# A change to a kernel

A Trainium2 kernel in raw Bass. Each change is traced through the code before it is run; then its result is given, and at the end why.

## The inputs

From the reference program:

~~~python
kernel_name = 'mk_xattn_ffn_d4_seqx_r8_657b22'
~~~

The reference program's inputs, by name, type and shape:

~~~text
x: float32 [4, 512, 128]
ctx_1024: float32 [4, 77, 128]
mask_BxS2_bk0: bool [4, 77]
mask_1x1xSxS2_fk1: float32 [1, 1, 512, 77]
L0_xattn_kv_gate: float32 []
L0_xattn_gamma_media: float32 [128]
L0_xattn_beta_media: float32 [128]
L0_xattn_gamma_lat: float32 [128]
L0_xattn_beta_lat: float32 [128]
L0_xattn_Wq: float32 [128, 512]
L0_xattn_Wk: float32 [128, 512]
L0_xattn_Wv: float32 [128, 512]
L0_xattn_Wout: float32 [512, 128]
L0_ffn_w_gate_w: float32 [128, 8]
L0_ffn_w_gate_b: float32 [8]
L0_ffn_W1: float32 [8, 128, 32]
L0_ffn_b1: float32 [8, 32]
L0_ffn_W2: float32 [8, 32, 128]
L0_ffn_b2: float32 [8, 128]
L1_xattn_Wq: float32 [128, 128]
L1_xattn_bq: float32 [128]
L1_xattn_Wk: float32 [128, 128]
L1_xattn_bk: float32 [128]
L1_xattn_Wv: float32 [128, 128]
L1_xattn_bv: float32 [128]
L1_xattn_Wo: float32 [128, 128]
L1_xattn_bo: float32 [128]
L1_ffn_w12: float32 [8, 256, 128]
L1_ffn_w3: float32 [8, 128, 128]
L1_ffn_shared_w1: float32 [512, 128]
L1_ffn_shared_w2: float32 [512, 128]
L1_ffn_shared_w3: float32 [128, 512]
L1_ffn_router_w: float32 [8, 128]
L1_ffn_expert_bias: float32 [8]
L2_xattn_Wq: float32 [128, 128]
L2_xattn_Wk: float32 [128, 128]
L2_xattn_Wv: float32 [128, 128]
L2_xattn_Wo: float32 [128, 128]
L2_ffn_gate_w: float32 [8, 128]
L2_ffn_gate_b: float32 [8]
L2_ffn_w1: float32 [8, 256, 128]
L2_ffn_b1: float32 [8, 256]
L2_ffn_w3: float32 [8, 256, 128]
L2_ffn_b3: float32 [8, 256]
L2_ffn_w2: float32 [8, 128, 128]
L2_ffn_b2: float32 [8, 128]
L2_ffn_sw1: float32 [256, 128]
L2_ffn_sb1: float32 [256]
L2_ffn_sw3: float32 [256, 128]
L2_ffn_sb3: float32 [256]
L2_ffn_sw2: float32 [128, 128]
L2_ffn_sb2: float32 [128]
L3_xattn_ln_gamma: float32 [128]
L3_xattn_ln_beta: float32 [128]
L3_xattn_w_q: float32 [128, 1024]
L3_xattn_w_kv: float32 [128, 2048]
L3_xattn_w_out: float32 [1024, 128]
L3_xattn_b_out: float32 [128]
L3_xattn_gate: float32 [1]
L3_ffn_router_w: float32 [16, 128]
L3_ffn_router_b: float32 [16]
L3_ffn_expert_w: float32 [16, 128, 128]
~~~

## The kernel

This version passes the check below. Parts that the changes do not touch are left out, as marked.

~~~python
from contextlib import ExitStack
import concourse.bass as bass
from concourse import mybir
ALU = mybir.AluOpType
ACT = mybir.ActivationFunctionType
AX = mybir.AxisListType.X
F32 = mybir.dt.float32
BF16 = mybir.dt.bfloat16
I32 = mybir.dt.int32
B = 4
S = 512
QT = S // 128
D = 128
KC = 77
KA = B * KC
BANK = 512
ROWS = 81
LN_EPS = 1e-5
NEG = -1e9
NEG_INF = -1e30
KEEP = S // 2
BITS = 31
UNROLL = 4
COLS = {}
# ... lines 25 to 29 left out
NCOLS = _at
ROWC = {}
# ... lines 32 to 35 left out
NROWC = _at
FW = {"f0": 8 + 256, "f1": 8 + 1024 + 2048, "f2": 8 + 9 * 512, "f3": 16 + 2048}
FOFF = {"f0": 0, "f1": FW["f0"], "f2": FW["f0"] + FW["f1"], "f3": FW["f0"] + FW["f1"] + FW["f2"]}
NFW = sum(FW.values())
STAGES_PER_BATCH = 3
STAGE = -(-NFW // (B * STAGES_PER_BATCH))
PW = {}
# ... lines 43 to 47 left out
NPW = _at
def build(nc, A, out, STAGES=8):
    with ExitStack() as ctx:
        def sb(name, shape, dt=F32):
            return ctx.enter_context(nc.sbuf_tensor(name, shape, dt))
        def sem(name):
            return ctx.enter_context(nc.semaphore(name))
        def sems(prefix, names):
            return {n: sem(prefix + n) for n in names.split()}
# ... lines 57 to 90 left out
        nm = sb("nm", [128, QT, ROWS + 15], BF16)
        nmT = sb("nmT", [ROWS, S], BF16)
        mx = sb("mx", [128, QT, 16])
        mr1 = sb("mr1", [128, QT, 16])
# ... lines 95 to 100 left out
        ps = ctx.enter_context(nc.psum_tensor("ps", [128, 8 * BANK], F32))
        def bank(i, n=BANK, rows=128, off=0):
            return ps[0:rows, i * BANK + off:i * BANK + off + n]
        def col(name, i=0):
            return cols[:, COLS[name][0] + i:COLS[name][0] + i + 1]
        def rowv(name):
            return rowc[:, ROWC[name][0]:ROWC[name][0] + ROWC[name][1]]
        def pwv(name):
            return pw[:, PW[name][0]:PW[name][0] + PW[name][1]]
# ... lines 110 to 112 left out
        MX = work[:, 2560:3072].bitcast(BF16).rearrange("p (h k) -> p h k", h=2)
# ... lines 114 to 145 left out
        N = sems("n_", "st var ep rstd xn tp xt xh xl st2 var2 ep2 rstd2 xn2")
        R = sems("p_", "gld gp gh gl mp mh ml vp ve vh vc vm")
        ATT = "mxp mx sT ex pl pv rc on"
        Z = sems("z_", "nmc nm nmt nmT atp at op")
        done = sem("done")
        L = [sems(f"a{i}_", ATT + (" res" if i % 2 else "")) for i in range(4)]
# ... lines 152 to 156 left out
        DIM = [64, 8, 8, 64]
        NH = [8, 16, 16, 16]
        WV = [512, 128, 128, 1024]
        GB = [sum(NH[:l]) // 4 for l in range(4)]
        HB = [sum(NH[:l]) for l in range(4)]
        CB = [sum(B * NH[k] * DIM[k] // 128 for k in range(l)) for l in range(4)]
        VB = [sum(B * ((w + 511) // 512) for w in WV[:l]) for l in range(4)]
        SC = [0.125, 8 ** -0.5, 8 ** -0.5, 0.125]
        def norm_of(i, b):
            return {"n": B * i + b, "n2": (B if i == 6 else 0) + b, "b": b, "i": i, "double": i in (0, 6),
                    "gamma": {0: "gamma_lat", 6: "ln_gamma"}.get(i), "beta": {0: "beta_lat", 6: "ln_beta"}.get(i)}
        def batches(eng, i, body):
            with eng.Fori(0, B - 1) as b:
                body(b, norm_of(i, b), norm_of(i, b + 1))
            body(B - 1, norm_of(i, B - 1), None if i in (1, len(order) - 1) else norm_of(i + 1, 0))
# ... lines 172 to 188 left out
        def dve_scale(dve, m, second=False):
            rs, out_, n = (N["rstd2"], N["xn2"], m["n2"]) if second else (N["rstd"], N["xn"], m["n"])
            dve.wait_ge(rs, n + 1)
            if not second and not (isinstance(m["n"], int) and m["n"] == 0):
                dve.wait_ge(N["tp"], m["n"])
            src = xn[:, :, :] if second else x[:, m["b"], :, :]
            for j in range(QT):
                last = nc.vector.tensor_scalar(xn[:, j, :], src[:, j, :], mv[:, j, 0:1], rstd[:, j:j + 1],
                                               ALU.subtract, ALU.mult)
            last.then_inc(out_, 1)
        def dve_norm(dve, m):
            dve_stats(dve, m)
            dve_scale(dve, m)
            if m["double"]:
                dve_stats(dve, m, True)
                dve_scale(dve, m, True)
        def pool_rstd(pool, m, second=False):
            var, ep, rs, n = (N["var2"], N["ep2"], N["rstd2"], m["n2"]) if second else (N["var"], N["ep"], N["rstd"], m["n"])
            pool.wait_ge(var, n + 1)
            nc.gpsimd.tensor_tensor(veps[:], mv[:, :, 1], epst[:], ALU.add).then_inc(ep, 1)
            pool.wait_ge(ep, n + 1)
            nc.gpsimd.tensor_tensor(rstd[:], veps[:], mhalf[:], ALU.pow).then_inc(rs, 1)
        def pool_low(pool, m):
            pool.wait_ge(N["xh"], m["n"] + 1)
            nc.gpsimd.tensor_tensor(xl[:, m["b"], :], xt[:], xh[:, m["b"], :], ALU.subtract).then_inc(N["xl"], 1)
        def pool_norm(pool, m):
            pool_rstd(pool, m)
            if m["double"]:
                pool_rstd(pool, m, True)
            pool_low(pool, m)
        def pe_norm(pe, m):
            pe.wait_ge(N["xn2"] if m["double"] else N["xn"], (m["n2"] if m["double"] else m["n"]) + 1)
            for j in range(QT):
                last = nc.tensor.transpose(bank(7, 128, off=128 * j), xn[:, j, :], identf[:])
            last.then_inc(N["tp"], 1)
        def act_norm(act, m):
            act.wait_ge(N["tp"], m["n"] + 1)
            if not (isinstance(m["n"], int) and m["n"] == 0):
                act.wait_ge(N["xl"], m["n"])
            if m["gamma"]:
                nc.scalar.activation(xt[:], bank(7), ACT.Identity, bias=col(m["beta"]), scale=col(m["gamma"])).then_inc(N["xt"], 1)
            else:
                nc.scalar.activation(xt[:], bank(7), ACT.Copy).then_inc(N["xt"], 1)
            act.wait_ge(N["xt"], m["n"] + 1)
            nc.scalar.activation(xh[:, m["b"], :], xt[:], ACT.Copy).then_inc(N["xh"], 1)
        def keys_parts(l):
            return (ch, cl) if l else (cxh, cxl)
        cxh = sb("cxh", [128, KA], BF16)
        cxl = sb("cxl", [128, KA], BF16)
        def v_steps(l):
            w = NH[l] * DIM[l]
            for b in range(B):
                for c in range(0, w, 512):
                    n = min(512, w - c)
                    hh = n // DIM[l]
                    d1 = DIM[l] + 1
                    o = (b * NH[l] + c // DIM[l]) * d1
                    yield b, c, n, [v[0:KC, o:o + hh * d1].rearrange("p (h d) -> p h d", d=d1)[:, :, 0:DIM[l]] for v in (Vh, Vl)]
        def sp_prep(sp, l):
            if l:
                sp.wait_ge(Z["atp"], CB[l])
            sp.dma_start(gw[0:DIM[l], :, 0:NH[l], :], A[f"g{l}"]).then_inc(R["gld"], 16)
        def pe_prep(pe, l):
            kh, kl = keys_parts(l)
            pe.wait_ge(R["gld"], 16 * (l + 1))
            J = DIM[l]
            if l == 1:
# ... lines 256 to 259 left out
                last.then_inc(m1["up"], 1)
            for g in range(NH[l] // 4):
                if g >= 2:
                    pe.wait_ge(R["gh"], GB[l] + g - 1)
# ... lines 264 to 269 left out
            if l == 0:
                pe.wait_ge(c0["xl"], 1)
            for h in range(NH[l]):
                if h % 4 == 0:
                    pe.wait_ge(R["gh"], GB[l] + h // 4 + 1)
# ... lines 275 to 307 left out
        def act_prep(act, l):
            if l == 1:
                act.wait_ge(m1["up"], 1)
                nc.scalar.activation(uws, bank(7, 32), ACT.Copy, scale=SC[1]).then_inc(m1["us"], 1)
            for g in range(NH[l] // 4):
                act.wait_ge(R["gp"], GB[l] + g + 1)
                o = bank(g % 2)
# ... lines 315 to 320 left out
            if l == 1:
                act.wait_ge(m1["us"], 1)
            for h in range(NH[l]):
                act.wait_ge(R["mp"], HB[l] + h + 1)
                o = bank(2 + h % 2, KA)
# ... lines 326 to 341 left out
            if l != 1:
                act.wait_ge(R["vm"], l + 1)
                for n, (b, c, w, dst) in enumerate(v_steps(l)):
                    act.wait_ge(R["vp"], VB[l] + n + 1)
                    src = bank(5 + n % 2, w, KC).rearrange("p (h d) -> p h d", d=DIM[l])
                    nc.scalar.activation(dst[0], src, ACT.Copy).then_inc(R["vh"], 1)
        def dve_prep(dve, l):
            for g in range(NH[l] // 4):
                dve.wait_ge(R["gh"], GB[l] + g + 1)
                o = Gl[:, 4 * g:4 * g + 4, :].rearrange("p h d -> p (h d)")
                nc.vector.scalar_tensor_tensor(o, bank(g % 2), SC[l], Gh[:, 4 * g:4 * g + 4, :].rearrange("p h d -> p (h d)"),
                                               ALU.mult, ALU.subtract).then_inc(R["gl"], 1)
            for h in range(NH[l]):
                dve.wait_ge(R["mh"], HB[l] + h + 1)
                nc.vector.tensor_tensor(Ml[:, h, :], bank(2 + h % 2, KA), Mh[:, h, :], ALU.subtract).then_inc(R["ml"], 1)
            dve.wait_ge(R["vm"], l + 1)
            for n, (b, c, w, dst) in enumerate(v_steps(l)):
                src = bank(5 + n % 2, w, KC).rearrange("p (h d) -> p h d", d=DIM[l])
                dve.wait_ge(R["vh"], VB[l] - (VB[1 + 1] - VB[1] if l > 1 else 0) + n + 1)
                nc.vector.tensor_tensor(dst[1], src, dst[0], ALU.subtract).then_inc(R["ve"], 1)
        def pool_prep(pool, l):
            if l:
                pool.wait_ge(L[l - 1]["pv"], B * (16 if l > 1 else 8 * 5))
            nc.gpsimd.memset(Vl[:], 0.0)
            nc.gpsimd.memset(Vh[:], 1.0).then_inc(R["vm"], 1)
# ... lines 367 to 383 left out
            vf = full[0][0:KC, :].rearrange("p (h d) -> p h d", d=8)
            vh, vl_ = [v[0:KC, 0:B * 16 * 9].rearrange("p (h d) -> p h d", d=9)[:, :, 0:8] for v in (Vh, Vl)]
            nc.gpsimd.tensor_copy(vh, vf).then_inc(R["vc"], 1)
            pool.wait_ge(R["vc"], 3)
            nc.gpsimd.tensor_tensor(vl_, vf, vh, ALU.subtract).then_inc(R["ve"], B)
            pool.wait_ge(m1["bqf"], 1)
            for b in range(B):
                last = nc.gpsimd.tensor_tensor(bqm[:, b, :, :], bqf[:, b * KC:(b + 1) * KC].unsqueeze(1).to_broadcast([16, 16, KC]),
                                               delta[:, :].unsqueeze(2).to_broadcast([16, 16, KC]), ALU.mult)
            last.then_inc(m1["chain"], 1)
            pool.wait_ge(m1["in_"], 16)
            n = 1
            nc.gpsimd.tensor_scalar(negm, negm, NEG, 1.0, ALU.mult, ALU.mult).then_inc(m1["chain"], 1)
            src = negm
            for i in range(3):
                n += 1
                pool.wait_ge(m1["chain"], n)
                nc.gpsimd.tensor_copy(mpart[i], src).then_inc(m1["chain"], 1)
                if i < 2:
                    n += 1
                    pool.wait_ge(m1["chain"], n)
                    nc.gpsimd.tensor_tensor(mres, src, mpart[i], ALU.subtract).then_inc(m1["chain"], 1)
                    src = mres
        GROUPS = [(0, 6), (6, 6), (12, 4)]
        def vslice(l, b, h):
            d1 = DIM[l] + 1
            return [v[0:KC, bass.ds((b * 16 + h) * d1, d1)] for v in (Vh, Vl)]
        MAX_STEPS = {8: (0, 1), 9: (2, 3), 10: (4, 5), 11: (6, 7), 12: (8,), 13: (9,), 14: (10,), 15: (11,)}
        def pe_max(pe, l, b, j):
            s = L[l]
            q, g = divmod(j, 3)
            h0, n = GROUPS[g]
            if j == 0:
                pe.wait_ge(N["xh"], s["first"] + b + 1)
            if j >= 2:
                pe.wait_ge(s["mx"], b * 12 + j - 1)
            xq = xh[:, b, 128 * q:128 * q + 128]
            o = bank(j % 2, n * KC).rearrange("p (h k) -> p h k", h=n)
            last = nc.tensor.matmul(o, xq, Mh[:, h0:h0 + n, bass.ds(b * KC, KC)], start=True, stop=l != 1)
            if l == 1:
                nc.tensor.matmul(o, ones[0:16, 0:128], bqm[:, b, h0:h0 + n, :], start=False, stop=False)
                for i in range(3):
                    last = nc.tensor.matmul(o, mpart[i][:, 128 * q:128 * q + 128],
                                            identb[0:KC, 0:KC].unsqueeze(1).to_broadcast([KC, n, KC]),
                                            start=False, stop=i == 2)
            last.then_inc(s["mxp"], 1)
        def dve_max(dve, l, b, j):
            s = L[l]
            q, g = divmod(j, 3)
            h0, n = GROUPS[g]
            dve.wait_ge(s["mxp"], b * 12 + j + 1)
            nc.vector.tensor_reduce(mx[:, q, h0:h0 + n], bank(j % 2, n * KC).rearrange("p (h k) -> p h k", h=n),
                                    AX, ALU.max).then_inc(s["mx"], 1)
        def ahead(m, nx):
            return nx is not None and nx["i"] == m["i"]
        def pe_scores(pe, l, b, h):
            s = L[l]
            if h >= 3:
                pe.wait_ge(m1["sm"] if l == 1 else s["ex"], b * 16 + h - 2)
            o = bank(2 + h % 3, S, KC)
            mh, ml = Mh[:, h, bass.ds(b * KC, KC)], Ml[:, h, bass.ds(b * KC, KC)]
            nc.tensor.matmul(o, mh, xh[:, b, :], start=True, stop=False)
            nc.tensor.matmul(o, mh, xl[:, b, :], start=False, stop=False)
            nc.tensor.matmul(o, ml, xh[:, b, :], start=False, stop=False)
            nc.tensor.matmul(o, sel0[:, h:h + 1].to_broadcast([ROWS, KC]), nmT[:], start=False, stop=True).then_inc(s["sT"], 1)
        def pe_begin(pe, l, b):
            pe_shift(pe, L[l], b)
            pe.wait_ge(N["xl"], L[l]["first"] + b + 1)
            for h in range(3):
                pe_scores(pe, l, b, h)
        def pe_attn(pe, l, b, m, nx):
            s = L[l]
            def values(h):
                pe.wait_ge(s["pl"], b * 16 + h + 1)
                d1 = DIM[l] + 1
                vh, vl_ = vslice(l, b, h)
                for q in range(QT):
                    if l == 3:
                        if h >= 2 and q == 0:
                            pe.wait_ge(s["on"], b * 16 + h - 1)
                        o = bank(5 + h % 2, d1, off=q * d1)
                    else:
                        o = bank(5 + q // 2, d1, off=(q % 2) * 16 * d1 + h * d1)
                    ph, pl = Ph[h % 3][0:KC, 128 * q:128 * q + 128], Pl[h % 3][0:KC, 128 * q:128 * q + 128]
                    nc.tensor.matmul(o, ph, vh, start=True, stop=False)
                    nc.tensor.matmul(o, ph, vl_, start=False, stop=False)
                    last = nc.tensor.matmul(o, pl, vh, start=False, stop=True)
                last.then_inc(s["pv"], 1)
            for h in range(16):
                if h < 13:
                    pe_scores(pe, l, b, h + 3)
                if ahead(m, nx):
                    for j in MAX_STEPS.get(h, ()):
                        pe_max(pe, l, nx["b"], j)
                values(h)
                if h == 5 and nx:
                    pe_norm(pe, nx)
            if nx:
                pe.wait_ge(N["xt"], nx["n"] + 1)
            if ahead(m, nx):
                pe.wait_ge(m1["sm"] if l == 1 else s["ex"], b * 16 + 16)
                pe_begin(pe, l, nx["b"])
            pe_out(pe, s, b, NH[l] * DIM[l] // 128, f"wo{l}", 16 if l == 3 else 2)
        def pe_shift(pe, s, b):
            pe.wait_ge(Z["nm"], s["zb"] + b + 1)
            o = bank(0, 256).bitcast(BF16)
            for q in range(QT):
                last = nc.tensor.transpose(o[0:ROWS, 128 * q:128 * q + 128], nm[:, q, 0:ROWS], identb[:])
            last.then_inc(Z["nmt"], 1)
            pe.wait_ge(Z["nmT"], s["zb"] + b + 1)
        def pe_out(pe, s, b, nchunk, wo, n_on):
            pe.wait_ge(s["on"], b * n_on + n_on)
            for c in range(nchunk):
                if c >= 2:
                    pe.wait_ge(Z["at"], s["cb"] + b * nchunk + c - 1)
                for q in range(QT):
                    last = nc.tensor.transpose(bank(c % 2, 128, off=128 * q), attn[:, q, 128 * c:128 * c + 128], identf[:])
                last.then_inc(Z["atp"], 1)
                if c:
                    pe_out_chunk(pe, s, b, c - 1, nchunk, wo)
            pe_out_chunk(pe, s, b, nchunk - 1, nchunk, wo)
        def pe_out_chunk(pe, s, b, c, nchunk, wo):
            pe.wait_ge(Z["at"], s["cb"] + b * nchunk + c + 1)
            for q in range(QT):
                last = nc.tensor.matmul(bank(7, 128, off=128 * q), aT[:, c % 2, 128 * q:128 * q + 128],
                                        pwv(wo)[:, 128 * c:128 * c + 128], start=(c == 0 and q == 0),
                                        stop=(c == nchunk - 1), skip_group_check=True)
            last.then_inc(Z["op"], 1)
        def act_out(act, s, b, nchunk):
            for c in range(nchunk):
                act.wait_ge(Z["atp"], s["cb"] + b * nchunk + c + 1)
                if c >= 2:
                    act.wait_ge(Z["op"], s["cb"] + b * nchunk + c - 1)
                nc.scalar.activation(aT[:, c % 2, :], bank(c % 2), ACT.Copy).then_inc(Z["at"], 1)
        def act_exp(act, s, n0, n, rows, bias=None, src=None):
            src = bank(3 + n % 2, S, rows) if src is None else src
            kw = {} if bias is None else {"bias": bias}
            if n >= 3:
                act.wait_ge(s["pv"], n0 + n - 2)
            nc.scalar.activation(Ph[n % 3][0:rows, :], src, ACT.Exp, **kw)
            if n >= 2:
                act.wait_ge(s["pl"], n0 + n - 1)
            nc.scalar.activation(Pf[n % 2][0:rows, :], src, ACT.Exp, **kw).then_inc(s["ex"], 1)
        def pool_attn(pool, l, b, m, nx):
            for h in range(16):
                pool_parts(pool, L[l], b * 16, h, KC)
                if h == 0 and nx:
                    pool_rstd(pool, nx)
                if h == 2 and nx and nx["double"]:
                    pool_rstd(pool, nx, True)
                if h == 10 and nx:
                    pool_low(pool, nx)
        def pool_parts(pool, s, n0, n, rows):
            pool.wait_ge(s["ex"], n0 + n + 1)
            nc.gpsimd.tensor_tensor(Pl[n % 3][0:rows, :], Pf[n % 2][0:rows, :], Ph[n % 3][0:rows, :],
                                    ALU.subtract).then_inc(s["pl"], 1)
        def act_attn(act, l, b, m, nx):
            s = L[l]
            if l == 1:
                nc.scalar.activation(bqb, bqT[:, b, :], ACT.Copy).then_inc(m1["bqb"], 1)
            if l == 1:
                act.wait_ge(m1["bqb"], b + 1)
            for h in range(16):
                if l == 1:
                    act.wait_ge(m1["sm"], b * 16 + h + 1)
                    act_exp(act, s, b * 16, h, KC, bqb[:, h:h + 1], masked[h % 3])
                else:
                    act.wait_ge(s["sT"], b * 16 + h + 1)
                    act_exp(act, s, b * 16, h, KC, src=bank(2 + h % 3, S, KC))
                if h == 7 and nx:
                    act_norm(act, nx)
            if ahead(m, nx):
                act_shift(act, s, nx["b"])
            act_out(act, s, b, NH[l] * DIM[l] // 128)
        def act_shift(act, s, b):
            act.wait_ge(Z["nmt"], s["zb"] + b + 1)
            nc.scalar.activation(nmT[:], bank(0, 256).bitcast(BF16)[0:ROWS, :], ACT.Copy).then_inc(Z["nmT"], 1)
        def dve_shift(dve, s, b, H, steps):
            dve.wait_ge(s["mx"], b * steps + steps)
            nc.vector.tensor_copy(nm[:, :, 0:H], mx[:, :, 0:H]).then_inc(Z["nmc"], 1)
            dve.wait_ge(Z["nmc"], (s["zb"] + b) * 4 + 1)
            nc.vector.tensor_tensor(mr1[:, :, 0:H], mx[:, :, 0:H], nm[:, :, 0:H], ALU.subtract).then_inc(Z["nmc"], 1)
            dve.wait_ge(Z["nmc"], (s["zb"] + b) * 4 + 2)
            nc.vector.tensor_copy(nm[:, :, 32:32 + H], mr1[:, :, 0:H]).then_inc(Z["nmc"], 1)
            dve.wait_ge(Z["nmc"], (s["zb"] + b) * 4 + 3)
            nc.vector.tensor_tensor(mr2[:, :, 0:H], mr1[:, :, 0:H], nm[:, :, 32:32 + H], ALU.subtract).then_inc(Z["nmc"], 1)
            dve.wait_ge(Z["nmc"], (s["zb"] + b) * 4 + 4)
            nc.vector.tensor_copy(nm[:, :, 64:64 + H], mr2[:, :, 0:H]).then_inc(Z["nm"], 1)
        def dve_attn(dve, l, b, m, nx):
            s = L[l]
            if nx:
                dve_stats(dve, nx)
            if l == 3:
                for h in range(16):
                    if ahead(m, nx):
                        for j in MAX_STEPS.get(h, ()):
                            dve_max(dve, l, nx["b"], j)
                        if h == 15:
                            dve_shift(dve, s, nx["b"], 16, 12)
                    dve_head(dve, s, b, h, 16, 1)
                    if h == 1 and nx:
                        dve_scale(dve, nx)
                        if nx["double"]:
                            dve_stats(dve, nx, True)
                    if h == 3 and nx and nx["double"]:
                        dve_scale(dve, nx, True)
            elif l == 1:
                def add_mask(h):
                    dve.wait_ge(s["sT"], b * 16 + h + 1)
                    if h >= 3:
                        dve.wait_ge(s["ex"], b * 16 + h - 2)
                    nc.vector.tensor_tensor(masked[h % 3], bank(2 + h % 3, S, KC), negm, ALU.add).then_inc(m1["sm"], 1)
                add_mask(0)
                add_mask(1)
                for h in range(16):
                    if h < 14:
                        add_mask(h + 2)
                    if h == 2 and nx:
                        dve_scale(dve, nx)
                    if ahead(m, nx):
                        for j in MAX_STEPS.get(h, ()):
                            dve_max(dve, l, nx["b"], j)
            else:
                if nx:
                    dve_scale(dve, nx)
                    if nx["double"]:
                        dve_stats(dve, nx, True)
                        dve_scale(dve, nx, True)
                if ahead(m, nx):
                    for j in range(3 * QT):
                        dve_max(dve, l, nx["b"], j)
            if l != 3:
                if ahead(m, nx):
                    dve_shift(dve, s, nx["b"], 16, 12)
                dve.wait_ge(s["pv"], b * 16 + 16)
                for i in range(2):
                    o = bank(5 + i, 288).rearrange("p (q h d) -> p q h d", q=2, d=9)
                    nc.vector.reciprocal(rec[:, 2 * i:2 * i + 2, :], o[:, :, :, 8]).then_inc(s["rc"], 1)
                    dve.wait_ge(s["rc"], b * 2 + i + 1)
                    nc.vector.tensor_tensor(attn[:, 2 * i:2 * i + 2, 0:128].rearrange("p q (h d) -> p q h d", d=8),
                                            o[:, :, :, 0:8], rec[:, 2 * i:2 * i + 2, :].unsqueeze(3).to_broadcast([128, 2, 16, 8]),
                                            ALU.mult).then_inc(s["on"], 1)
            n = NH[l] * DIM[l] // 128
            dve.wait_ge(Z["op"], s["cb"] + b * n + n)
            dve_res(dve, l, s, b)
        def dve_head(dve, s, b, h, H, nc_):
            dve.wait_ge(s["pv"], (b * H + h + 1) * nc_)
            o = bank(5 + h % 2, QT * 65).rearrange("p (q d) -> p q d", d=65)
            nc.vector.reciprocal(rec[:, :, h], o[:, :, 64]).then_inc(s["rc"], 1)
            dve.wait_ge(s["rc"], b * H + h + 1)
            nc.vector.tensor_tensor(attn[:, :, 64 * h:64 * h + 64], o[:, :, 0:64],
                                    rec[:, :, h:h + 1].to_broadcast([128, QT, 64]), ALU.mult).then_inc(s["on"], 1)
        def dve_res(dve, l, s, b):
            xb = x[:, b, :, :].rearrange("p q d -> p (q d)")
            if l == 1:
                nc.vector.tensor_tensor(xb, bank(7), xb, ALU.add).then_inc(s["res"], 1)
                dve.wait_ge(s["res"], b + 1)
                nc.vector.tensor_tensor(x[:, b, :, :], x[:, b, :, :], rowv("bo").unsqueeze(1).to_broadcast([128, QT, D]),
                                        ALU.add).then_inc(done, 1)
            elif l == 3:
                nc.vector.scalar_tensor_tensor(xb, bank(7), tg[:, 0:1], xb, ALU.mult, ALU.add).then_inc(s["res"], 1)
# ... lines 645 to 665 left out
        def keys0_at(n):
            return ([0] if n == 11 else []) + [j // 4 + 1 for j in MAX0.get(n, ()) if j % 4 == 1 and j < STEPS0 - 4]
        def pe_keys_max(pe, b, h):
            if h == 0:
                pe.wait_ge(kq["kgh"], b + 1)
            else:
                pe.wait_ge(kmp["xh"], b * 8 + h)
            nc.tensor.matmul(bank(7), Gh[:, h, :], kgh[:, b, :], start=True, stop=True).then_inc(kmp["xp"], 1)
        def act_keys_max(act, b, h):
            act.wait_ge(kmp["xp"], b * 8 + h + 1)
            nc.scalar.activation(MX[:, h % 2, :], bank(7), ACT.Copy).then_inc(kmp["xh"], 1)
        def pe_max0(pe, b, j):
            h, q = divmod(j, 4)
            if q == 0:
                pe.wait_ge(kmp["xh"], b * 8 + h + 1)
            xq = xh[:, b, 128 * q:128 * q + 128]
            nc.tensor.matmul(bank(0), xq, MX[:, h % 2, :], start=True, stop=True)
            o = bank(1, KC)
            nc.tensor.matmul(o, xq, Mh[:, h, bass.ds(b * KC, KC)], start=True, stop=False)
            nc.tensor.matmul(o, ones[0:1, 0:128], negr[:, bass.ds(b * KC, KC)], start=False, stop=True).then_inc(L[0]["mxp"], 1)
        def dve_max0(dve, b, j):
            h, q = divmod(j, 4)
            dve.wait_ge(L[0]["mxp"], b * STEPS0 + j + 1)
            nc.vector.tensor_reduce(mx[:, q, h:h + 1], ps[:, 0:512 + KC], AX, ALU.max).then_inc(L[0]["mx"], 1)
        def pe_first0(pe):
            pe.wait_ge(N["xh"], 1)
            pe_keys_max(pe, 0, 0)
            for j in range(STEPS0):
                if j:
                    pe.wait_ge(L[0]["mx"], j)
                pe_max0(pe, 0, j)
                if j % 4 == 1 and j < STEPS0 - 4:
                    pe_keys_max(pe, 0, j // 4 + 1)
        def pe_attn0(pe, b, m, nx):
            s = L[0]
            def keys(h):
                if h:
                    pe.wait_ge(kmp["ml"], b * 8 + h)
                nc.tensor.matmul(bank(2), Gh[:, h, :], kgh[:, b, :], start=True, stop=False)
                nc.tensor.matmul(bank(2), Gh[:, h, :], kgl[:, b, :], start=False, stop=False)
                nc.tensor.matmul(bank(2), Gl[:, h, :], kgh[:, b, :], start=False, stop=True).then_inc(kmp["mp"], 1)
            def latent_values(c):
                if c >= 2:
                    pe.wait_ge(vl["e"], b * 4 + c - 1)
                nc.tensor.matmul(bank(5 + c % 2), kgf[:, 128 * c:128 * c + 128], pwv("wv0"), start=True, stop=True).then_inc(vl["p"], 1)
            pe.wait_ge(kq["kgl"], b + 1)
            latent_values(0)
            latent_values(1)
            keys(0)
            pe_shift(pe, s, b)
            latent_values(2)
            latent_values(3)
            pe.wait_ge(N["xl"], s["first"] + b + 1)
            def scores(n):
                h, c = divmod(n, 5)
                if n >= 2:
                    pe.wait_ge(s["ex"], b * 40 + n - 1)
                if c == 0:
                    pe.wait_ge(kmp["ml"], b * 8 + h + 1)
                if c < 4:
                    o, w = bank(3 + n % 2), 128
                    mh, ml = MLh[:, h % 2, 128 * c:128 * c + 128], MLl[:, h % 2, 128 * c:128 * c + 128]
                else:
                    o, w = bank(3 + n % 2, S, KC), KC
                    mh, ml = Mh[:, h, bass.ds(b * KC, KC)], Ml[:, h, bass.ds(b * KC, KC)]
                nc.tensor.matmul(o, mh, xh[:, b, :], start=True, stop=False)
                nc.tensor.matmul(o, mh, xl[:, b, :], start=False, stop=False)
                nc.tensor.matmul(o, ml, xh[:, b, :], start=False, stop=False)
                nc.tensor.matmul(o, sel0[:, h:h + 1].to_broadcast([ROWS, w]), nmT[:], start=False, stop=True).then_inc(s["sT"], 1)
            def values(n):
                h, c = divmod(n, 5)
                pe.wait_ge(s["pl"], b * 40 + n + 1)
                if c == 0:
                    if h >= 2:
                        pe.wait_ge(s["on"], b * 8 + h - 1)
                    elif h == 0:
                        pe.wait_ge(vl["e"], b * 4 + 4)
                w = 128 if c < 4 else KC
                for q in range(QT):
                    vh, vlo = ([v[:, c, h, :] for v in (VLh, VLl)] if c < 4 else
                               [v[0:KC, bass.ds((b * 8 + h) * 65, 65)] for v in (Vh, Vl)])
                    o = bank(5 + h % 2, 65, off=65 * q)
                    ph, pl = Ph[n % 3][0:w, 128 * q:128 * q + 128], Pl[n % 3][0:w, 128 * q:128 * q + 128]
                    nc.tensor.matmul(o, ph, vh, start=(c == 0 and q == 0), stop=False, skip_group_check=True)
                    nc.tensor.matmul(o, ph, vlo, start=False, stop=False, skip_group_check=True)
                    last = nc.tensor.matmul(o, pl, vh, start=False, stop=c == 4, skip_group_check=True)
                last.then_inc(s["pv"], 1)
            scores(0)
            scores(1)
            for n in range(UNITS0):
# ... lines 756 to 759 left out
                if n == 7 and nx:
                    pe_norm(pe, nx)
                if ahead(m, nx):
                    if n == 11:
                        pe_keys_max(pe, nx["b"], 0)
# ... lines 765 to 772 left out
            if nx:
                pe.wait_ge(N["xt"], nx["n"] + 1)
            pe_out(pe, s, b, 4, "wo0", 8)
        def act_gate_keys(act, m):
            act.wait_ge(N["xt"], m["n"] + 1)
            nc.scalar.activation(kgf, xt[:], ACT.Copy, scale=col("kv_gate")).then_inc(kq["kg"], 1)
            act.wait_ge(kq["kg"], m["b"] + 1)
            nc.scalar.activation(kgh[:, m["b"], :], kgf, ACT.Copy).then_inc(kq["kgh"], 1)
        def act_first0(act):
            act_gate_keys(act, norm_of(0, 0))
            for h in range(8):
                act_keys_max(act, 0, h)
        def act_attn0(act, b, m, nx):
            s = L[0]
            def keys(h):
                act.wait_ge(kmp["mp"], b * 8 + h + 1)
                nc.scalar.activation(MLh[:, h % 2, :], bank(2), ACT.Copy).then_inc(kmp["mh"], 1)
            def latent_values(c):
                act.wait_ge(vl["p"], b * 4 + c + 1)
                nc.scalar.activation(VLh[:, c, :, 0:64], bank(5 + c % 2).rearrange("p (h d) -> p h d", d=64), ACT.Copy).then_inc(vl["h"], 1)
# ... lines 793 to 800 left out
            for n in range(UNITS0):
# ... lines 802 to 805 left out
                if n == 8 and nx:
                    act_norm(act, nx)
                    if ahead(m, nx):
                        act_gate_keys(act, nx)
                if ahead(m, nx):
                    for h in keys0_at(n - 1):
                        act_keys_max(act, nx["b"], h)
            act_out(act, s, b, 4)
        def dve_attn0(dve, b, m, nx):
            s = L[0]
            def keys(h):
                dve.wait_ge(kmp["mh"], b * 8 + h + 1)
                nc.vector.tensor_tensor(MLl[:, h % 2, :], bank(2), MLh[:, h % 2, :], ALU.subtract).then_inc(kmp["ml"], 1)
            def latent_values(c):
                dve.wait_ge(vl["h"], b * 4 + c + 1)
                nc.vector.tensor_tensor(VLl[:, c, :, 0:64], bank(5 + c % 2).rearrange("p (h d) -> p h d", d=64),
                                        VLh[:, c, :, 0:64], ALU.subtract).then_inc(vl["e"], 1)
# ... lines 823 to 829 left out
            for n in range(UNITS0):
# ... lines 831 to 834 left out
                if n == 4 and nx and nx["double"]:
                    dve_scale(dve, nx, True)
                if ahead(m, nx):
                    for j in MAX0.get(n, ()):
                        dve_max0(dve, nx["b"], j)
# ... lines 840 to 845 left out
            dve_head(dve, s, b, 7, 8, 5)
            if ahead(m, nx):
                dve_shift(dve, s, nx["b"], 8, STEPS0)
            dve.wait_ge(Z["op"], s["cb"] + b * 4 + 4)
            dve_res(dve, 0, s, b)
        def dve_weights(dve, b, k):
            n = b * STAGES_PER_BATCH + k
            dve.wait_ge(fsp["ld"], n * 16 + 16)
            h, l_ = [part[:, bass.ds(n * STAGE, STAGE)] for part in (fh, fl)]
            nc.vector.tensor_copy(h, stage).then_inc(fsp["hi"], 1)
            dve.wait_ge(fsp["hi"], n + 1)
            nc.vector.tensor_tensor(l_, stage, h, ALU.subtract).then_inc(fsp["lo"], 1)
        def pool_attn0(pool, b, m, nx):
            s = L[0]
            for n in range(UNITS0):
                pool_parts(pool, s, b * 40, n, 128 if n % 5 < 4 else KC)
                if n == 0 and nx:
                    pool_rstd(pool, nx)
                if n == 3 and nx and nx["double"]:
                    pool_rstd(pool, nx, True)
                if n == 10 and nx:
                    pool_low(pool, nx)
                    if ahead(m, nx):
                        pool_gate_keys(pool, nx)
        def pool_gate_keys(pool, m):
            pool.wait_ge(kq["kgh"], m["b"] + 1)
            nc.gpsimd.tensor_tensor(kgl[:, m["b"], :], kgf, kgh[:, m["b"], :], ALU.subtract).then_inc(kq["kgl"], 1)
        FN = "c lg sp h "
        F = [sems(f"f{i}_", FN + more) for i, more in enumerate(("lgs g", "yo gt xo aa", "lgs yo gt xo aa t1 t2 bb cc dd ee ff ys m7", "lgs"))]
        for i in range(4):
            L[i].update(first=2 * i * B, first2=B if i == 3 else 0, zb=i * B, cb=CB[i])
            F[i].update(first=(2 * i + 1) * B)
        EN = [8, 8, 8, 16]
        TOP = [2, 2, 2, 6]
# ... lines 880 to 888 left out
        def fw(f, off, n, part=fh):
            return part[:, FOFF[f"f{f}"] + off:FOFF[f"f{f}"] + off + n]
        def pe_router(pe, f, b):
            s = F[f]
            E = EN[f]
            pe.wait_ge(N["xl"], s["first"] + b + 1)
            for q in range(QT):
                o = bank(7, E, off=E * q)
                a, c = xh[:, b, 128 * q:128 * q + 128], xl[:, b, 128 * q:128 * q + 128]
                nc.tensor.matmul(o, a, fw(f, 0, E), start=True, stop=False)
                nc.tensor.matmul(o, a, fw(f, 0, E, fl), start=False, stop=False)
                last = nc.tensor.matmul(o, c, fw(f, 0, E), start=False, stop=True)
            last.then_inc(s["lg"], 1)
        def chainer(eng, sem_, b, per):
            n = [0]
            def link(ins):
                n[0] += 1
                ins.then_inc(sem_, 1)
                eng.wait_ge(sem_, b * per + n[0])
            return link, n
        def dve_rank(dve, link, f, score):
            E = EN[f]
# ... lines 911 to 926 left out
        def dve_logits(dve, link, f, b, bias):
            s = F[f]
            E = EN[f]
            dve.wait_ge(s["lg"], b + 1)
            src = bank(7, QT * E).rearrange("p (q e) -> p q e", e=E)
            if bias:
                link(nc.vector.tensor_tensor(lg[:, :, 0:E], src, rowv(bias).unsqueeze(1).to_broadcast([128, QT, E]), ALU.add))
            else:
                link(nc.vector.tensor_copy(lg[:, :, 0:E], src))
        def dve_softmax(dve, link, f, b):
            s = F[f]
            E = EN[f]
            link(nc.vector.tensor_reduce(rsm[:, :, 0:1], lg[:, :, 0:E], AX, ALU.max))
            link(nc.vector.tensor_tensor(lg[:, :, 0:E], lg[:, :, 0:E], rsm[:, :, 0:1].to_broadcast([128, QT, E]), ALU.subtract))
            nc.vector.memset(rsm[:, :, 3:4], 0.0).then_inc(s["lgs"], 1)
            dve.wait_ge(s["sp"], b + 1)
            link(nc.vector.tensor_reduce(rsm[:, :, 1:2], sc_[:, :, 0:E], AX, ALU.add))
            link(nc.vector.reciprocal(rsm[:, :, 2:3], rsm[:, :, 1:2]))
            link(nc.vector.tensor_tensor(sc_[:, :, 0:E], sc_[:, :, 0:E], rsm[:, :, 2:3].to_broadcast([128, QT, E]), ALU.mult))
        def act_exp_logits(act, f, b):
            s = F[f]
            act.wait_ge(s["lgs"], b + 1)
            nc.scalar.activation(sc_[:, :, 0:EN[f]], lg[:, :, 0:EN[f]], ACT.Exp).then_inc(s["sp"], 1)
# ... lines 950 to 953 left out
        RT = work[0:32, 4096:4608]
# ... lines 955 to 964 left out
            def pe_batch(b, m, nx):
                pe_router(pe, 0, b)
                for g in range(2):
                    o = bank(g)
                    wh, wl = fw(0, 8 + 128 * g, 128), fw(0, 8 + 128 * g, 128, fl)
                    nc.tensor.matmul(o, wh, xh[:, b, :], start=True, stop=False)
                    nc.tensor.matmul(o, wh, xl[:, b, :], start=False, stop=False)
                    nc.tensor.matmul(o, wl, xh[:, b, :], start=False, stop=True).then_inc(s["h"], 1)
                if nx:
                    pe.wait_ge(s["lgs"], b + 1)
                    pe_norm(pe, nx)
# ... lines 976 to 998 left out
        def act_f0(act):
            s = F[0]
            def act_batch(b, m, nx):
                act_exp_logits(act, 0, b)
                for g in range(2):
                    act.wait_ge(s["h"], 2 * b + g + 1)
                    nc.scalar.activation(G0[:, b, g, :], bank(g), ACT.Gelu, bias=col("b1", g)).then_inc(s["g"], 1)
                if nx:
                    act_norm(act, nx)
            batches(act, 1, act_batch)
            if ("a", 1) in order:
                act_prep(act, 1)
        def dve_f0(dve):
            s = F[0]
            def dve_batch(b, m, nx):
                PER = 12
                link, n = chainer(dve, s["c"], b, PER)
                if nx:
                    dve_stats(dve, nx)
                dve_logits(dve, link, 0, b, "w_gate_b")
                dve_softmax(dve, link, 0, b)
                if nx:
                    dve_scale(dve, nx)
                dve_rank(dve, link, 0, sc_[:, :, 0:8])
                link(nc.vector.tensor_tensor(ms[:, b, :, :], sc_[:, :, 0:8], rank[:, :, 0:8], ALU.mult))
                assert n[0] == PER, n[0]
            batches(dve, 1, dve_batch)
            k = [0]
            def lk(ins):
                k[0] += 1
                ins.then_inc(r0["ch"], 1)
                dve.wait_ge(r0["ch"], k[0])
# ... lines 1031 to 1078 left out
        def pe_hidden_free(pe, s, b, U, nprod, k):
            u = (k - 4) // nprod
            if nprod == 2:
                pe.wait_ge(s["aa"], b * U + u + 1)
            elif k % 4 < 2:
                pe.wait_ge(s["gt"], (b * U + u) * 2 + k % 4 + 1)
            else:
                pe.wait_ge(s["t2"], (b * U + u) * 2 + k % 4 - 1)
        def pe_units(pe, f, b, units, nprod, wdown, whid, nx):
            s = F[f]
            U = len(units)
            def hidden(u):
                for i in range(nprod):
                    k = nprod * u + i
                    if k >= 4:
                        pe_hidden_free(pe, s, b, U, nprod, k)
                    wh, wl = whid(u, i, fh), whid(u, i, fl)
                    o = bank(k % 4)
                    nc.tensor.matmul(o, wh, xh[:, b, :], start=True, stop=False)
                    nc.tensor.matmul(o, wh, xl[:, b, :], start=False, stop=False)
                    nc.tensor.matmul(o, wl, xh[:, b, :], start=False, stop=True).then_inc(s["h"], 1)
            def down(u):
                pe.wait_ge(s["aa"], b * U + u + 1)
                if u >= 2:
                    pe.wait_ge(s["ys" if f == 2 else "yo"], b * U + u - 1)
                for q in range(QT):
                    last = nc.tensor.matmul(bank(5 + u % 2, 128, off=128 * q), hb[8 + u % 2][:, 128 * q:128 * q + 128],
                                            wdown(u), start=True, stop=True)
                last.then_inc(s["xo"], 1)
# ... lines 1108 to 1115 left out
        def dve_gated_add(dve, s, b, U, u, g):
            dve.wait_ge(s["xo"], b * U + u + 1)
            if u:
                dve.wait_ge(s["yo"], b * U + u)
            for q in range(QT):
                o = bank(5 + u % 2, 128, off=128 * q)
                xq = x[:, b, q, :]
                if g is None:
                    last = nc.vector.tensor_tensor(xq, o, xq, ALU.add)
                else:
                    last = nc.vector.scalar_tensor_tensor(xq, o, g(q), xq, ALU.mult, ALU.add)
            last.then_inc(s["yo"], 1)
        U1 = [("s", c) for c in range(4)] + [("e", e) for e in range(8)]
        def whid1(u, i, part):
            kind, n = U1[u]
            off = 8 + (512 * i + 128 * n if kind == "s" else 1024 + 256 * n + 128 * i)
            return fw(1, off, 128, part)
        def wdown1(u):
            kind, n = U1[u]
            return pwv("sw3" if kind == "s" else "w3")[:, 128 * n:128 * n + 128]
        def pe_f1(pe):
            def pe_batch(b, m, nx):
                pe_router(pe, 1, b)
                pe_units(pe, 1, b, U1, 2, wdown1, whid1, nx)
            batches(pe, 3, pe_batch)
        def act_f1(act):
            s = F[1]
            U = len(U1)
            def act_batch(b, m, nx):
                act.wait_ge(s["lg"], b + 1)
                nc.scalar.activation(sc_[:, :, 0:8], bank(7, 32).rearrange("p (q e) -> p q e", e=8), ACT.Sigmoid).then_inc(s["sp"], 1)
                for u in range(U):
                    act.wait_ge(s["h"], (b * U + u) * 2 + 1)
                    if u >= 2:
                        act.wait_ge(s["aa"], b * U + u - 1)
                    nc.scalar.activation(hb[u % 2], bank((2 * u) % 4), ACT.Silu).then_inc(s["gt"], 1)
                    if u == 6 and nx:
                        act_norm(act, nx)
            batches(act, 3, act_batch)
        def dve_f1(dve):
            s = F[1]
            U = len(U1)
            def dve_batch(b, m, nx):
                PER = 7
# ... lines 1160 to 1165 left out
                def g_of(u):
                    kind, e = U1[u]
                    return None if kind == "s" else lambda q: gates[:, q, e:e + 1]
# ... lines 1169 to 1188 left out
        both = [hb[7], hb[10]]
        scaled = [P4[:, 2, :], P4[:, 4, :]]
        def whid2(u, i, part):
            return fw(2, 8 + 512 * u + 128 * i, 128, part)
        def wdown2(u):
            return pwv("w2_2")[:, 128 * u:128 * u + 128]
# ... lines 1195 to 1214 left out
                def scale_output(u):
                    act.wait_ge(s["xo"], b * U2 + u + 1)
                    if u >= 2:
                        act.wait_ge(s["yo"], b * U2 + u - 1)
                    for q in range(QT):
                        last = nc.scalar.activation(scaled[u % 2][:, 128 * q:128 * q + 128], bank(5 + u % 2, 128, off=128 * q),
                                                    ACT.Copy, scale=cwx[:, q, u:u + 1])
                    last.then_inc(s["ys"], 1)
# ... lines 1223 to 1242 left out
        def dve_f2(dve):
            s = F[2]
            def dve_batch(b, m, nx):
                PER = 13 + 9
# ... lines 1247 to 1287 left out
            def add_output(u):
                xb = x[:, b, :, :].rearrange("p q d -> p (q d)")
                nc.gpsimd.tensor_tensor(xb, scaled[u % 2], xb, ALU.add).then_inc(s["yo"], 1)
# ... lines 1291 to 1307 left out
        def STEP3(n):
            return 2 * (n // 8) + n % 2, n % 8 // 2
# ... lines 1310 to 1327 left out
        def act_f3(act):
            def act_batch(b, m, nx):
                act_exp_logits(act, 3, b)
                if nx:
                    act_norm(act, nx)
            batches(act, 7, act_batch)
# ... lines 1334 to 1462 left out
        def _(dve):
# ... lines 1464 to 1481 left out
            for k, i in order:
                if k == "a":
# ... lines 1484 to 1487 left out
                    for j in range(12 if i else STEPS0):
                        dve_max(dve, i, 0, j) if i else dve_max0(dve, 0, j)
                    dve_shift(dve, L[i], 0, NH[i], 12 if i else STEPS0)
                    batches(dve, 2 * i, lambda b, m, nx: dve_attn0(dve, b, m, nx) if i == 0 else dve_attn(dve, i, b, m, nx))
                else:
                    (dve_f0, dve_f1, dve_f2, dve_f3)[i](dve)
        @block.tensor
        def _(pe):
            pe.wait_ge(in_w, 16 * 5)
            pe.wait_ge(const, 4)
            pe.wait_ge(c0["xn"], 1)
            for b in range(B):
                last = nc.tensor.transpose(bank(7, KC, off=KC * b), crow[:, b, :], identf[0:KC, 0:KC])
            last.then_inc(c0["tp"], 1)
            pe_prep(pe, 0)
            for k, i in order:
                if k == "a":
                    if i > 1:
                        pe_prep(pe, i)
                    if i == 1:
                        pe.wait_ge(m1["chain"], 7)
                    if i < 2:
                        pe_norm(pe, norm_of(2 * i, 0))
                    pe.wait_ge(R["ml"], HB[i] + NH[i])
                    if i == 0:
                        pe_first0(pe)
                    else:
                        for j in range(12):
                            pe_max(pe, i, 0, j)
                        pe_begin(pe, i, 0)
                    batches(pe, 2 * i, lambda b, m, nx: pe_attn0(pe, b, m, nx) if i == 0 else pe_attn(pe, i, b, m, nx))
                else:
                    pe.wait_ge(done, F[i]["first"])
                    (pe_f0, pe_f1, pe_f2, pe_f3)[i](pe)
def layout(inputs):
    import numpy as np
    bf16 = mybir.dt.np(mybir.dt.bfloat16)
    I = {k: np.asarray(v) for k, v in inputs.items()}
    f = np.float32
    t = {}
    t["x"] = I["x"].reshape(B, QT, 128, D).transpose(2, 0, 1, 3)
    c = I["ctx_1024"]
    t["ctxT"] = c.reshape(KA, D).T
    t["ctxr"] = c.transpose(1, 0, 2)
    mask = I["mask_BxS2_bk0"]
    t["mk8"] = mask.T
    t["mr8"] = mask.reshape(1, KA)
    t["maskT"] = I["mask_1x1xSxS2_fk1"].reshape(S, KC).T
    def whole(v):
        return np.broadcast_to(v.reshape(1, -1), (128, v.size))
    def hidden2(v, sv):
        w = np.concatenate([v, sv[None]], 0)
        return w[:, 0::2].T, w[:, 1::2].T
    b1e, b1o = hidden2(I["L2_ffn_b1"], I["L2_ffn_sb1"])
    b3e, b3o = hidden2(I["L2_ffn_b3"], I["L2_ffn_sb3"])
    hb = np.stack([b1e, b1o, b3e, b3o], 2).reshape(128, 36)
    t["cols"] = np.concatenate([I["L0_xattn_gamma_media"][:, None], I["L0_xattn_beta_media"][:, None],
# ... lines 1545 to 1557 left out
    def heads(wq, wk, n):
        return np.stack([wk.reshape(D, n, -1).transpose(2, 1, 0), wq.reshape(D, n, -1).transpose(2, 1, 0)], 1)
# ... lines 1560 to 1564 left out
    def chunks(w):
        return w.reshape(-1, 128, w.shape[1]).transpose(1, 0, 2).reshape(128, -1)
# ... lines 1567 to 1600 left out
def kernel(**inputs):
# ... lines 1602 to 1607 left out
    for name, a in arrays.items():
        feeds[f"in_{name}"] = a
        aps[name] = nc.dram_tensor(f"in_{name}", a.shape, mybir.dt.from_np(a.dtype), kind="ExternalInput").ap()
    out = nc.dram_tensor("out_x", (128, B, QT, D), F32, kind="ExternalOutput").ap()
# ... lines 1612 to 1615 left out
~~~

## The check

Each version is built for the chip and then run in the instruction-level simulator with its race detector on. The run must end, and the outputs must be finite and agree with the reference within bounds. A version can fail by a data race, a semaphore race, a deadlock, NaN or inf, wrong values, a read of memory that it has not written, or a refusal by the build. The simulator fills memory that was never written with NaN and refuses most reads of bytes that still belong to an earlier tile.

## Change 1, to the kernel above

~~~diff
--- before.py
+++ after.py
@@ -408,7 +408,7 @@
         def vslice(l, b, h):
             d1 = DIM[l] + 1
             return [v[0:KC, bass.ds((b * 16 + h) * d1, d1)] for v in (Vh, Vl)]
-        MAX_STEPS = {8: (0, 1), 9: (2, 3), 10: (4, 5), 11: (6, 7), 12: (8,), 13: (9,), 14: (10,), 15: (11,)}
+        MAX_STEPS = {7: (0, 1), 8: (2, 3), 9: (4, 5), 10: (6, 7), 11: (8, 9), 12: (10,), 13: (11,)}
         def pe_max(pe, l, b, j):
             s = L[l]
             q, g = divmod(j, 3)
@@ -447,7 +447,7 @@
             nc.tensor.matmul(o, ml, xh[:, b, :], start=False, stop=False)
             nc.tensor.matmul(o, sel0[:, h:h + 1].to_broadcast([ROWS, KC]), nmT[:], start=False, stop=True).then_inc(s["sT"], 1)
         def pe_begin(pe, l, b):
-            pe_shift(pe, L[l], b)
+            pe.wait_ge(Z["nmT"], L[l]["zb"] + b + 1)
             pe.wait_ge(N["xl"], L[l]["first"] + b + 1)
             for h in range(3):
                 pe_scores(pe, l, b, h)
@@ -475,22 +475,25 @@
                 if ahead(m, nx):
                     for j in MAX_STEPS.get(h, ()):
                         pe_max(pe, l, nx["b"], j)
+                if h == 15 and ahead(m, nx):
+                    pe_shift(pe, s, nx["b"])
                 values(h)
-                if h == 5 and nx:
+                if h == 4 and nx:
                     pe_norm(pe, nx)
             if nx:
                 pe.wait_ge(N["xt"], nx["n"] + 1)
             if ahead(m, nx):
+                pe.wait_ge(Z["nmT"], s["zb"] + nx["b"] + 1)
+            pe_out(pe, s, b, NH[l] * DIM[l] // 128, f"wo{l}", 16 if l == 3 else 2)
+            if ahead(m, nx):
                 pe.wait_ge(m1["sm"] if l == 1 else s["ex"], b * 16 + 16)
                 pe_begin(pe, l, nx["b"])
-            pe_out(pe, s, b, NH[l] * DIM[l] // 128, f"wo{l}", 16 if l == 3 else 2)
         def pe_shift(pe, s, b):
             pe.wait_ge(Z["nm"], s["zb"] + b + 1)
             o = bank(0, 256).bitcast(BF16)
             for q in range(QT):
                 last = nc.tensor.transpose(o[0:ROWS, 128 * q:128 * q + 128], nm[:, q, 0:ROWS], identb[:])
             last.then_inc(Z["nmt"], 1)
-            pe.wait_ge(Z["nmT"], s["zb"] + b + 1)
         def pe_out(pe, s, b, nchunk, wo, n_on):
             pe.wait_ge(s["on"], b * n_on + n_on)
             for c in range(nchunk):
@@ -531,7 +534,7 @@
                     pool_rstd(pool, nx)
                 if h == 2 and nx and nx["double"]:
                     pool_rstd(pool, nx, True)
-                if h == 10 and nx:
+                if h == 9 and nx:
                     pool_low(pool, nx)
         def pool_parts(pool, s, n0, n, rows):
             pool.wait_ge(s["ex"], n0 + n + 1)
@@ -550,7 +553,7 @@
                 else:
                     act.wait_ge(s["sT"], b * 16 + h + 1)
                     act_exp(act, s, b * 16, h, KC, src=bank(2 + h % 3, S, KC))
-                if h == 7 and nx:
+                if h == 5 and nx:
                     act_norm(act, nx)
             if ahead(m, nx):
                 act_shift(act, s, nx["b"])
@@ -578,7 +581,7 @@
                     if ahead(m, nx):
                         for j in MAX_STEPS.get(h, ()):
                             dve_max(dve, l, nx["b"], j)
-                        if h == 15:
+                        if h == 14:
                             dve_shift(dve, s, nx["b"], 16, 12)
                     dve_head(dve, s, b, h, 16, 1)
                     if h == 1 and nx:
@@ -603,6 +606,8 @@
                     if ahead(m, nx):
                         for j in MAX_STEPS.get(h, ()):
                             dve_max(dve, l, nx["b"], j)
+                        if h == 13:
+                            dve_shift(dve, s, nx["b"], 16, 12)
             else:
                 if nx:
                     dve_scale(dve, nx)
@@ -612,9 +617,8 @@
                 if ahead(m, nx):
                     for j in range(3 * QT):
                         dve_max(dve, l, nx["b"], j)
+                    dve_shift(dve, s, nx["b"], 16, 12)
             if l != 3:
-                if ahead(m, nx):
-                    dve_shift(dve, s, nx["b"], 16, 12)
                 dve.wait_ge(s["pv"], b * 16 + 16)
                 for i in range(2):
                     o = bank(5 + i, 288).rearrange("p (q h d) -> p q h d", q=2, d=9)
@@ -715,6 +719,7 @@
             pe_shift(pe, s, b)
             latent_values(2)
             latent_values(3)
+            pe.wait_ge(Z["nmT"], s["zb"] + b + 1)
             pe.wait_ge(N["xl"], s["first"] + b + 1)
             def scores(n):
                 h, c = divmod(n, 5)
@@ -1514,6 +1519,7 @@
                     else:
                         for j in range(12):
                             pe_max(pe, i, 0, j)
+                        pe_shift(pe, L[i], 0)
                         pe_begin(pe, i, 0)
                     batches(pe, 2 * i, lambda b, m, nx: pe_attn0(pe, b, m, nx) if i == 0 else pe_attn(pe, i, b, m, nx))
                 else:
~~~

### Trace

1. Hunks in order.
- `MAX_STEPS`: steps j=0..11 now spread over h=7..13 instead of 8..15; touches banks 0/1, `mxp`, `mx`.
- `pe_begin`: calls no `pe_shift`, only waits `Z["nmT"]`.
- `pe_attn`: `pe_shift` at h==15 before `values(15)`; `pe_norm` at h==4; wait on `nmT`, then `pe_out`, then `pe_begin`.
- `pe_shift`: loses its trailing `nmT` wait.
- Pool: `pool_low` at h==9. Act: `act_norm` at h==5.
- DVE: `dve_shift` at h==14 (l==3), at h==13 (l==1), after the max loop (l==2).
- `pe_attn0`: an `nmT` wait after `latent_values(3)`. Block start: `pe_shift(pe, L[i], 0)` before `pe_begin`.

2. Does the new `MAX_STEPS` cover every j once? {0,1},{2,3},{4,5},{6,7},{8,9},{10},{11} gives 12, so `mxp` and `mx` advance 12 per batch, matching `b * 12 + j + 1` and the shift's `b * steps + steps`. For l==1 and l==3 PE and DVE use the same table.

3. Can PE and DVE block each other in the max steps, l==3? PE at h=7 issues j=0,1 with no `mx` wait. At h=8, j=3 waits for mx 2, from `dve_max(1)` at DVE h=7, which sits behind `dve_head(6)` and so needs pv 7; PE did `values(6)` already. At h=11, j=9 waits for mx 8, from DVE h=10 behind head(9), pv 10: issued. At h=13, j=11 waits for mx 10, from DVE h=11 behind head(10), pv 11: issued. `values(h)` waits for `on` at h-1, that is head(h-2), and DVE's max steps before it concern PE steps already issued. No cycle.

4. l==3 shift. DVE at h=14 runs `dve_shift` after head(13), which needs pv 14, and mx 12, its own. PE at h=15 waits for nm only after `values(14)`, whose `on` wait is 13 (head 12). Head(14) needs pv 15, already issued. Then PE `values(15)` waits for `on` 14 (head 13). It closes.

5. l==1. DVE at h=13: `add_mask(15)` needs sT 16 (PE h=12) and ex 13; exp(12) needs pv 10 and pl 11. `dve_max(11)` needs PE h=13, behind `values(12)`, needing pl 13 and thus ex 13 and sm 13, already met. The shift follows; PE reaches nm at h=15 with nothing pending on DVE. At DVE h=7, `add_mask(9)` wants sT 10 from PE h=6, fine.

6. l==2. DVE does `dve_scale`, the 12 maxima, the shift, and only then `dve.wait_ge(s["pv"], b * 16 + 16)`. PE's `pe_shift` precedes `values(15)`; if the DVE shift were still behind the pv wait, this would hang. The hunk removes it from `if l != 3` and puts it in the else branch, and the l==1 branch has its own. Count per batch: one shift, four `nmc`, one `nm`. Closed.

7. Norm chain. PE h=4: `pe_norm` needs xn (l==1: DVE h=2; l==3: h=1, or xn2 at h=3 for i=6). DVE h=3 second scale is behind head(3), pv 4, and rstd2, from Pool h==2. PE has passed `values(3)`; `values(4)` needs head(2). Act h=5: exp(5) needs sT 6 (PE h=2), pv 3 and pl 4; then tp, from PE h=4, whose `pe_scores(7)` needs ex or sm 5: met. PE h=7 `pe_max(0)` waits for `N["xh"]`, written at Act h=5. Pool h=9 waits for xh, also from there. No cycle.

8. Is bank 7 free for the earlier `pe_norm`? From a block's second batch on, its earlier content is the `pe_out` sum read by `dve_res`. The xn increment comes from a DVE instruction queued after `dve_res`, and DVE is strict FIFO by the Trainium skill's TensorE page. `pe_out` writes bank 7 after `pe.wait_ge(N["xt"], nx["n"] + 1)`, which remains before it. `xt` itself is guarded by Act's `N["xl"]` wait. `xh[:, nx]` and `xl[:, nx]` are slots of another batch, whose earlier readers ended long before.

9. Removed `nmT` wait in `pe_shift`: who may overwrite bank 0 while Act reads it, and who reads nmT early? Callers: `pe_attn` h==15, followed only by `values(15)` in banks 5/6, then the `nmT` wait before `pe_out` transposes into bank 0. Block start: `pe_begin` waits for it first. `pe_attn0`: between shift and wait stand `latent_values(2)` and `(3)`, banks 5 and 6; scores come after the wait. The PSUM page of the Trainium skill names the collision as per bank and quadrant; no shared bank arises here.

10. Does Act overwrite nmT while scores of the current batch read it? `act_shift` follows exp(15), which waited for sT 16, or sm 16 after sT 16. All sixteen scores finished. Is nm overwritten by DVE while an earlier `pe_shift` reads it? DVE has waited for `mxp` of matmuls issued after that shift, and the MATMULs complete in program order.

11. Bank 0 under `pe_shift`: `pe_max(10)` was read by `dve_max(10)`, and nm follows mx 12. Bank 1 under `pe_out` chunk 1 at l==3: `pe_max(11)`, same cover. Bank 0/1 under the next batch's `pe_max(0)`,`(1)` with no `mx` wait: the last users are `pe_out` transposes, and `pe_out_chunk` waits for `at` on every chunk.

12. `pe_out` before `pe_begin`: does Act get stuck? Act runs `act_shift` (nmt issued before `values(15)`), then `act_out` on `atp`. PE waits for nmT, then `on` full: l==3 head(15) needs pv 16; l 1/2 need pv 16. All issued. DVE then waits for `op`, which PE gives before the next scores. Next-batch scores use banks 2, 3, 4, whose readers are covered by the ex/sm 16 wait kept before `pe_begin`. `values(0)` next reuses banks 5/6, covered by `on` in `pe_out`. `masked[0]` in the next `add_mask(0)` is read by exp(15); DVE waited for pv 16, which follows ex 16.

13. Last batch: `ahead` is false, so there is no shift, no maxima and no `pe_begin`; DVE and Act are gated alike. Across four batches: start 1 plus 3 ahead gives 4 nm, nmt, nmT, matching `zb = i * B`. Act's block-start shift and the details of `act_attn0` are in omitted lines that the diff does not change; for them the PE only waits later than before, never for more.

14. Weighing: no cycle, no unguarded bank and no changed arithmetic was found. The riskiest new access is the `pe_out` transpose into bank 0 right after Act's read of the shift result, closed by `pe.wait_ge(Z["nmT"], s["zb"] + nx["b"] + 1)`. The forecast is a pass, with the omitted lines as the remaining doubt.

Verdict before the run: it passes the check (chance of passing: 90 in 100).

### Result

The version passed the check.

## Why change 1 passed

A near version failed with a data race:

~~~text
PsumBankConflict: PSUM bank conflict (core 0): PE WRITE(ps) and the earlier Activation READ(ps) both use PSUM bank 0, partitions 0-31, and nothing orders them: the earlier instruction is Activation instruction #561 and engine PE is only synchronized with Activation instructions through #560.
Prior Instruction I-2153 : ACT Activation wait:S[z_nmt]>=R[Activation_tmp_2150] out=[dt.bfloat16@nmT_set:[[512, 81], [1, 512]]] in=[dt.bfloat16@ps_set:[[8192, 81], [1, 512]], 0, 1, 0] func=ActivationFunctionType.Copy  update:S[z_nmT]++1
[cut]
~~~

From that version to this one:

~~~diff
--- before.py
+++ after.py
@@ -483,4 +483,6 @@
             if nx:
                 pe.wait_ge(N["xt"], nx["n"] + 1)
+            if ahead(m, nx):
+                pe.wait_ge(Z["nmT"], s["zb"] + nx["b"] + 1)
             pe_out(pe, s, b, NH[l] * DIM[l] // 128, f"wo{l}", 16 if l == 3 else 2)
             if ahead(m, nx):
~~~

The change moves `pe_out` in front of `pe_begin` and takes the `nmT` wait out of `pe_shift`. The easiest break is PSUM bank 0. `pe_shift` transposes `nm` into `bank(0, 256)` at h == 15, and Activation's `act_shift` copies `bank(0, 256)` into `nmT`. `pe_out` then transposes `attn` into `bank(c % 2, ...)`, which is bank 0 for c = 0.

The line that orders them stands just before `pe_out`: `pe.wait_ge(Z["nmT"], s["zb"] + nx["b"] + 1)`.

The near version lacks exactly this wait. `pe_out`'s own wait on `s["on"]` goes back through `pv` and `pl` to `ex`, so it covers Activation's work only through the last exponential. `act_shift` comes after the last of them in Activation's queue. The message agrees: PE is synchronized through #560, while the earlier read, updating `z_nmT`, is #561. #560 is likely the last `Pf` exponential, and the PE write is likely `pe_out`'s first transpose; the cut message does not print either. The `nmT` wait in `pe_begin` comes too late there.

The rule is in the message (same bank and partitions, nothing orders them) and in the Trainium skill's PSUM page (bank and quadrant). Before the change, `pe_shift`'s trailing wait inside `pe_begin`, ahead of `pe_out`, protected the copy.

The trace in hindsight. The forecast was right. Step 9 decided it: it asked who may overwrite bank 0 while Activation reads it, and named the `nmT` wait before the `pe_out` transposes. Step 14 again picked that access as the riskiest, and the near version's message confirms the choice. Two steps contain a slip that does not change the forecast. Step 6 says the shift was "still behind the pv wait", but before the change `dve_shift` already stood ahead of `dve.wait_ge(s["pv"], b * 16 + 16)`, so for l==2 the hunk moves it without changing that order. Step 11 says the last users of banks 0 and 1 are `pe_out` transposes, but for l 1 and 2 `pe_out` has one chunk and writes only bank 0; bank 1 was last used by `pe_max(11)`, whose read by `dve_max(11)` is covered by the `nm` wait. The recounts hold: twelve max steps; `mx` 8 for j=9 and 10 for j=11; `on` 13 and 14 for `values(14)` and `values(15)`; `ex` 13 for `add_mask(15)`; four `nmc` and one `nm` per batch. Step 13 rested on left-out lines for Activation's block-start shift and `act_attn0`; the pass settles that doubt for the simulator. A run on a chip: not run.

To carry over. When a trailing wait is taken out of a helper that fills a PSUM bank for another engine to copy, find at each call site the next write to that bank and check that a wait that covers the copy (here the one on the copy's own semaphore, `nmT`) precedes it. A wait that reaches only the copying engine's earlier instruction does not cover the copy.
